# A change to a kernel

A Trainium2 kernel in raw Bass. Each change is traced through the code before it is run; then its result is given, and at the end why.

## The inputs

The reference program's inputs, by name, type and shape:

~~~text
L0_attn_x: float32 [16, 512, 256]
L0_attn_Wr: float32 [256, 256]
L0_attn_Wk: float32 [256, 256]
L0_attn_Wv: float32 [256, 256]
L0_attn_Wo: float32 [256, 256]
L0_attn_W1: float32 [1024, 256]
L0_attn_b1: float32 [1024]
L0_attn_W2: float32 [256, 1024]
L0_attn_b2: float32 [256]
L0_attn_ln1_g: float32 [256]
L0_attn_ln1_b: float32 [256]
L0_attn_ln2_g: float32 [256]
L0_attn_ln2_b: float32 [256]
L0_ffn_We: float32 [8, 256, 256]
L0_ffn_be: float32 [8, 256]
L0_ffn_Wg: float32 [256, 8]
L0_ffn_bg: float32 [8]
~~~

## The kernel

This version passes the check below. Parts that the changes do not touch are left out, as marked.

~~~python
from contextlib import ExitStack
import concourse.bass as bass
from concourse import mybir
F32 = mybir.dt.float32
F32R = mybir.dt.float32r
U32 = mybir.dt.uint32
ALU = mybir.AluOpType
ACT = mybir.ActivationFunctionType
P = 128
B, T, D, F, E = 16, 512, 256, 1024, 8
STEPS = 16
N = STEPS * B
CHUNKS = T // STEPS
TILES = N // P
DK = D // P
FK = F // P
RKV_TILES = 3 * DK
EPS = 1e-5
THRESHOLD = 2.0
DECAY = 0.9
COL_H1 = RKV_TILES * B
COL_H2 = COL_H1 + FK * B
COLS = COL_H2 + DK * B
LAG_X = -2
LAG_RKV = -1
LAG_Y = 1
LAG_S = 3
LAG_Z = 5
LAG_M = 6
LAG_F = 7
LIF_BEATS = CHUNKS + 4
FIRST_STEADY = LAG_F
UNROLL = 4
STEADY_TURNS = (CHUNKS - 1 + LAG_RKV + 1 - FIRST_STEADY) // UNROLL
FIRST_DRAIN = FIRST_STEADY + UNROLL * STEADY_TURNS
LAST_FULL = CHUNKS - 1 + LAG_Y
LAST_BEAT = CHUNKS - 1 + LAG_F
C_B1, C_B2, C_G1, C_BE1 = 0, FK, FK + DK, FK + 2 * DK
C_BG = C_BE1 + DK
C_IOTA = C_BG + TILES * E
C_ID = C_IOTA + E
C_G2 = C_ID + P
C_BE2 = C_G2 + D
C_BEXP = C_BE2 + D
C_ALL = C_BEXP + D
PIECE = DK * D
PIECE0 = DK * (D + E)
W1_PIECES = DK * F // PIECE
W2_PIECES = FK * D // PIECE
PIECES = W1_PIECES + W2_PIECES + E
RAW_SLOTS = 4
ROW_HH, ROW_LH, ROW_HL = 0, 32, 64
STACK = ROW_HL + E
STEADY = dict(y=(0, 1, 2, 3, 4), z_sum=5, spikes_h1=7, fin_sum=5,
              gate=(6, 7, 8, 9, 12, 13, 14, 14, 15, 16, 18, 20), add_e0=(18, 22),
              ln1_sum=7, ln1_stats=(8, 9), ln1_aggr=10, ln1_norm=13,
              ln2_stats=(11, 12), ln2_aggr=13, ln2_scale=(16, 17), ln2_add=19,
              ln3_stats=20, ln3_aggr=21, ln3_shift=24, x3_low=30,
              fin_stats=25, fin_aggr=26, fin_shift=28)
FILL = dict(z_sum=-1, y=(-1,) * 5, spikes_h1=-1, fin_sum=-1,
            gate=(4, 5, 6, 7, 9, 10, 10, 11, 12, 13, 17, 18), add_e0=(14, 15),
            ln1_sum=2, ln1_stats=(3, 4), ln1_aggr=5, ln1_norm=9,
            ln2_stats=(0, 1), ln2_aggr=2, ln2_scale=(6, 7), ln2_add=8,
            ln3_stats=9, ln3_aggr=10, ln3_shift=16, x3_low=31,
            fin_stats=25, fin_aggr=26, fin_shift=31)
DRAIN = dict(z_sum=-1, y=(-1,) * 5, spikes_h1=-1, fin_sum=-1,
             gate=(-1, 0, 1, 2, 3, 4, 5, 6, 6, 7, 12, 13), add_e0=(11, 12),
             ln1_sum=-1, ln1_stats=(-1, -1), ln1_aggr=-1, ln1_norm=4,
             ln2_stats=(0, 1), ln2_aggr=2, ln2_scale=(2, 5), ln2_add=8,
             ln3_stats=9, ln3_aggr=10, ln3_shift=14, x3_low=26,
             fin_stats=16, fin_aggr=17, fin_shift=22)
class Beat:
    def __init__(self, k, turn=None):
        self.k, self.turn = k, turn
    @property
    def edge(self):
        return self.turn is None and (self.k < FIRST_STEADY or self.k > LAST_FULL)
    @property
    def halves(self):
        return self.turn is None and self.k < LAG_Z
    def value(self, per, lag, add=0):
        n = per * (self.k - lag) + add
        return n if self.turn is None else self.turn * (UNROLL * per) + n
    def has(self, lag):
        return self.turn is not None or 0 <= self.k - lag < CHUNKS + (lag == LAG_X)
    def lif(self):
        return self.turn is not None or 0 <= self.k < LIF_BEATS
    def chunk(self, lag):
        return self.value(1, lag)
    def slot(self, lag, slots):
        return (self.k - lag) % slots
    def fills(self, add=0):
        if self.turn is not None:
            return self.turn * (UNROLL * 8) + 8 * self.k - 4 + add
        done = lambda lag: min(max(self.k - lag, 0), CHUNKS)
        return 3 * done(LAG_RKV) + 4 * done(LAG_Y) + done(LAG_S) + add
    def w2_fills(self):
        return self.fills(-4 if self.turn is not None or Beat(self.k - 1).has(LAG_Y) else 0)
    def loads(self, lag, slots):
        n = 16 * ((self.k - lag) // slots + 1)
        return n if self.turn is None else self.turn * (16 * UNROLL // slots) + n
def some(n):
    return not isinstance(n, int) or n > 0
def build(nc, x_T, x_tok, w_rkv, w_o, w_1, w_2, w_e0, w_e, consts, out):
    with ExitStack() as ctx:
        def sb(name, shape, dt=F32):
            return ctx.enter_context(nc.sbuf_tensor(name, shape, dt))
        def sem(name):
            return ctx.enter_context(nc.semaphore(name))
# ... lines 110 to 124 left out
        U = sb("U", [P, 2, STEPS, COLS])
        V = sb("V", [P, COLS])
# ... lines 127 to 136 left out
        s1 = sb("s1", [P, FK, N], F32R)
        z = sb("z", [P, DK, N])
        xb = sb("xb", [P, TILES, D])
        w = sb("w", [P, TILES, D])
        x3 = sb("x3", [P, TILES, D])
        x3_hi, x3_lo = sb("x3_hi", [P, 2, DK, N], F32R), sb("x3_lo", [P, 2, DK, N], F32R)
        term = sb("term", [P, RAW_SLOTS, PIECE0])
        psum_terms = sb("psum_terms", [P, TILES, D])
        acc = sb("acc", [P, 2, TILES, D])
        res = sb("res", [P, TILES, D])
        logit = sb("logit", [P, TILES, E])
        top = sb("top", [P, TILES, 8])
        top_at = sb("top_at", [P, TILES, 8], U32)
        top_atf = sb("top_atf", [P, TILES, 2])
# ... lines 151 to 161 left out
        ps_proj = ctx.enter_context(nc.psum_tensor("ps_proj", [P, 2, 2, N], F32))
        ps_attn = ctx.enter_context(nc.psum_tensor("ps_attn", [P, 2, 256], F32))
        ps_zx = ctx.enter_context(nc.psum_tensor("ps_zx", [P, 2, 256], F32))
        ps_e0 = ctx.enter_context(nc.psum_tensor("ps_e0", [P, TILES, 512], F32))
        ps_e = ctx.enter_context(nc.psum_tensor("ps_e", [P, 2, TILES, D], F32))
# ... lines 167 to 176 left out
        out_stored = sem("out_stored")
# ... lines 178 to 185 left out
        ln2_steps, ln3_steps = sem("ln2_steps"), sem("ln3_steps")
        x3T_done, x3_hi_ready, x3_lo_ready = sem("x3T_done"), sem("x3_hi_ready"), sem("x3_lo_ready")
        rstd_ready = [sem(f"rstd_ready{i}") for i in range(4)]
        e0_done, expert_done = sem("e0_done"), sem("expert_done")
        gate_steps, gexp_ready = sem("gate_steps"), sem("gexp_ready")
        gateT_done, gateT_ready, bias_done = sem("gateT_done"), sem("gateT_ready"), sem("bias_done")
        e0_added, term_ready, sum_steps = sem("e0_added"), sem("term_ready"), sem("sum_steps")
        fin_steps, x3_ready, res_ready = sem("fin_steps"), sem("x3_ready"), sem("res_ready")
        dve_waited, pool_waited = sem("dve_waited"), sem("pool_waited")
        Y_STEPS, LN1_STEPS, LN2_STEPS, LN3_STEPS, GATE_STEPS, FIN_STEPS, SUM_STEPS = 7, 7, 8, 5, 17, 6, 7
        GATES_DONE = 15
        def pieces_of(p):
            if p < W1_PIECES:
                s = slice(p * PIECE, (p + 1) * PIECE)
                return w_1[:, s], w1_hi[:, s], w1_lo[:, s], PIECE
            p -= W1_PIECES
            if p < W2_PIECES:
                s = slice(p * PIECE, (p + 1) * PIECE)
                return w_2[:, s], w2_hi[:, s], w2_lo[:, s], PIECE
            p -= W2_PIECES
            if p == 0:
                return w_e0, we0_hi[:, :], we0_lo[:, :], PIECE0
            return w_e[p - 1], we_hi[:, p - 1, :], we_lo[:, p - 1, :], PIECE
        def pieces_in(k):
            per = {-1: range(0, 4), 0: range(4, 8), 1: range(8, 11), 2: range(11, 14), 3: range(14, 16)}
            return per.get(k, range(0))
        def run_beats(eng, beat):
            for k in range(LAG_X, FIRST_STEADY):
                beat(Beat(k))
            with eng.Fori(0, STEADY_TURNS) as turn:
                for u in range(UNROLL):
                    beat(Beat(FIRST_STEADY + u, turn))
            for k in range(FIRST_DRAIN, LAST_BEAT + 1):
                beat(Beat(k))
        block = ctx.enter_context(nc.Block())
        @block.sync
        def _(sp):
            def load_xt(b):
                if some(b.value(1, LAG_X + 1)):
                    sp.wait_ge(x_lo_ready, b.value(1, LAG_X + 1))
                s = b.slot(LAG_X, 2)
                sp.dma_start(xt[:, s], x_T[b.chunk(LAG_X)]).then_inc(xt_loaded[s], 16)
            def beat(b):
                if b.has(LAG_X):
                    load_xt(b)
                if b.turn is None and b.k == LAG_X:
                    for f in range(3):
                        sp.dma_start(wrkv_raw[:, f, :], w_rkv[f]).then_inc(wrkv_loaded[f], 16)
                    sp.dma_start(cst[:], consts).then_inc(consts_loaded, 16)
                    sp.dma_start(wo[:], w_o).then_inc(wo_loaded, 16)
                if b.turn is None:
                    for p in pieces_in(b.k):
                        src, _, _, n = pieces_of(p)
                        if some(p - RAW_SLOTS + 1):
                            sp.wait_ge(split_lo, p - RAW_SLOTS + 1)
                        sp.dma_start(term[:, p % RAW_SLOTS, 0:n], src).then_inc(raw_loaded[p % RAW_SLOTS], 16)
                if b.has(LAG_Y - 1):
                    if some(b.value(LN1_STEPS, LAG_Y, 1)):
                        sp.wait_ge(ln1_steps, b.value(LN1_STEPS, LAG_Y, 1))
                    sp.dma_start(xa[:], x_tok[b.chunk(LAG_Y - 1)]).then_inc(xa_loaded, 16)
                if b.has(LAG_Z - 1):
                    if some(b.value(LN2_STEPS, LAG_Z, LN2_STEPS)):
                        sp.wait_ge(ln2_steps, b.value(LN2_STEPS, LAG_Z, LN2_STEPS))
                    sp.dma_start(xb[:], x_tok[b.chunk(LAG_Z - 1)]).then_inc(xb_loaded, 16)
            run_beats(sp, beat)
        @block.tensor
        def _(pe):
            def split_product(dst, parts):
                mm, n = None, 3 * len(parts)
                i = 0
                for a_hi, a_lo, b_hi, b_lo in parts:
                    for lhs, rhs in ((a_hi, b_hi), (a_lo, b_hi), (a_hi, b_lo)):
                        mm = pe.matmul(dst, lhs, rhs, start=(i == 0), stop=(i == n - 1))
                        i += 1
                return mm
            def proj_bank(b, fill):
                if some(b.fills(fill - 1)):
                    pe.wait_ge(proj_read, b.fills(fill - 1))
                base = b.fills() if b.turn is None else 0
                return (base + fill) % 2
# ... lines 266 to 272 left out
                    def cols(k):
                        c = k * D + e * P
                        return slice(c, c + P)
# ... lines 276 to 279 left out
            def attn(b):
                pe.wait_ge(y_steps, b.value(Y_STEPS, LAG_Y, Y_STEPS))
                if some(b.value(DK, LAG_Y)):
                    pe.wait_ge(x1_ready, b.value(DK, LAG_Y))
                if some(b.value(1, LAG_M)):
                    pe.wait_ge(gateT_ready, b.value(1, LAG_M))
                for j in range(TILES):
                    for k in range(DK):
                        mm = pe.matmul(ps_attn[:, j, :], y[:, k * N + j * P:k * N + (j + 1) * P],
                                       wo[:, k, :], start=(k == 0), stop=(k == DK - 1))
                mm.then_inc(attn_done, 1)
            def transpose4(dst, src_tile, done):
                for i in range(2):
                    for j in range(2):
                        mm = pe.transpose(dst[:, i, j * P:(j + 1) * P], src_tile(i, j), ident)
                mm.then_inc(done, 1)
            def w2(b, fill):
                bank = proj_bank(b, fill)
                pe.wait_ge(s1_ready, b.value(1, LAG_S, 1))
                for e in range(DK):
                    for ft in range(FK):
                        for part, wp in enumerate((w2_hi, w2_lo)):
                            c = ft * D + e * P
                            mm = pe.matmul(ps_proj[:, bank, e, :], wp[:, c:c + P], s1[:, ft, :],
                                           start=(ft == 0 and part == 0), stop=(ft == FK - 1 and part == 1))
                mm.then_inc(proj_filled, 1)
# ... lines 306 to 308 left out
                    def cols(k, e):
                        c = k * F + (2 * f + e) * P
                        return slice(c, c + P)
# ... lines 312 to 324 left out
            def x3_tile(b, lag, k, j):
                s = b.slot(lag, 2)
                return x3_hi[:, s, k, j * P:(j + 1) * P], x3_lo[:, s, k, j * P:(j + 1) * P]
            def expert0(b):
                pe.wait_ge(x3_lo_ready, b.value(1, LAG_M, 1))
                if some(b.value(2, LAG_M)):
                    pe.wait_ge(e0_added, b.value(2, LAG_M))
                for j in range(TILES):
                    mm = split_product(ps_e0[:, j, 0:D + E],
                                       [(*x3_tile(b, LAG_M, k, j), we0_hi[:, k * (D + E):(k + 1) * (D + E)],
                                         we0_lo[:, k * (D + E):(k + 1) * (D + E)]) for k in range(DK)])
                mm.then_inc(e0_done, 1)
            def expert(b, e):
                if some(b.value(E - 1, LAG_M, e - 2)):
                    pe.wait_ge(term_ready, b.value(E - 1, LAG_M, e - 2))
                bank = (b.slot(LAG_M, 2) * (E - 1) + e - 1) % 2
                for j in range(TILES):
                    mm = split_product(ps_e[:, bank, j, :],
                                       [(*x3_tile(b, LAG_M, k, j), we_hi[:, e - 1, k * D:(k + 1) * D],
                                         we_lo[:, e - 1, k * D:(k + 1) * D]) for k in range(DK)])
                mm.then_inc(expert_done, 1)
            def gates_T(b):
                pe.wait_ge(gate_steps, b.value(GATE_STEPS, LAG_M, GATE_STEPS))
                for j in range(TILES):
                    mm = pe.transpose(ps_attn[0:STACK, j, 0:P], gate_parts[:, j, :].bitcast(F32), ident)
                mm.then_inc(gateT_done, 1)
            def biases(b):
                pe.wait_ge(gateT_ready, b.value(1, LAG_M, 1))
                if b.has(LAG_Z):
                    pe.wait_ge(x3_lo_ready, b.value(1, LAG_Z, 1))
                if b.turn is None and b.k == LAG_M:
                    pe.wait_ge(bias_lo_ready, 1)
                for j in range(TILES):
                    mm = pe.matmul(ps_zx[:, j, :], gate_T[:, j, :], bias_stack[:], start=True, stop=True)
                mm.then_inc(bias_done, 1)
            def z_T(b):
                pe.wait_ge(z_ready, b.value(2, LAG_Z, 2))
                if b.has(LAG_F):
                    pe.wait_ge(fin_steps, b.value(FIN_STEPS, LAG_F, 1))
                transpose4(ps_zx, lambda j, k: z[:, k, j * P:(j + 1) * P], zT_done)
            def beat(b):
                edge = b.edge
                if b.has(LAG_Z) and edge and b.k < FIRST_STEADY:
                    z_T(b)
                if b.has(LAG_M) and b.k > LAG_M:
                    expert0(b)
                if b.has(LAG_Z) and edge and b.k > FIRST_STEADY:
                    z_T(b)
                if b.has(LAG_RKV) and not edge:
                    rkv(b, 0)
                if b.has(LAG_Y):
                    if b.turn is None and b.k == LAG_Y:
                        pe.wait_ge(wo_loaded, 16)
                        pe.wait_ge(consts_loaded, 16)
                    attn(b)
                if b.has(LAG_Z) and not edge:
                    z_T(b)
                if b.has(LAG_M) and b.k == LAG_M:
                    pe.wait_ge(split_lo, PIECES)
                    expert0(b)
                fill = 0
                if b.has(LAG_RKV):
                    for f in range(3):
                        if f or edge:
                            rkv(b, f)
                    fill += 3
                if b.has(LAG_S):
                    if b.turn is None and b.k == LAG_S:
                        pe.wait_ge(split_lo, W1_PIECES + W2_PIECES)
                    w2(b, fill)
                    fill += 1
                if b.has(LAG_Y):
                    pe.wait_ge(ln1_steps, b.value(LN1_STEPS, LAG_Y, LN1_STEPS))
                    transpose4(ps_attn, lambda k, j: x1n[:, j, k * P:(k + 1) * P], x1T_done)
                if b.has(LAG_M):
                    for e in (1, 2, 3):
                        expert(b, e)
                if b.has(LAG_Y):
                    if b.turn is None and b.k == LAG_Y:
                        pe.wait_ge(split_lo, W1_PIECES)
                    w1(b, fill)
                if b.has(LAG_M):
                    expert(b, 4)
                if b.has(LAG_Z):
                    pe.wait_ge(x3_ready, b.value(1, LAG_Z, 1))
                    transpose4(ps_zx, lambda k, j: x3[:, j, k * P:(k + 1) * P], x3T_done)
                if b.has(LAG_M):
                    gates_T(b)
                    for e in (5, 6, 7):
                        expert(b, e)
                    biases(b)
            run_beats(pe, beat)
        @block.scalar
        def _(act):
            def copy(out_, in_):
                return nc.scalar.activation(out_, in_, ACT.Identity)
            def to_lif(b, fill, col, tiles, bias):
# ... lines 422 to 425 left out
                if bias is None:
                    v = dst[:, :, col:col + tiles * B].rearrange("p t (g b) -> p g t b", b=B)
                    copy(v, ps_proj[:, bank, 0:tiles, :].rearrange("p g (t b) -> p g t b", b=B)).then_inc(proj_read, 1)
                    return
                for e in range(tiles):
                    last = nc.scalar.activation(dst[:, :, col + e * B:col + (e + 1) * B],
                                                ps_proj[:, bank, e, :].rearrange("p (t b) -> p t b", b=B),
                                                ACT.Identity, bias=cst[:, bias + e:bias + e + 1])
                last.then_inc(proj_read, 1)
            def read_x1(b):
                slot = b.slot(LAG_Y, 4)
# ... lines 437 to 443 left out
                        read_expert(b, 1)
                    for dst, done in ((x1_hi[:], x1_hi_ready), (x1[:, slot], x1_ready)):
                        nc.scalar.activation(dst[:, k, :], ps_attn[:, k, :], ACT.Identity,
                                             bias=cst[:, C_BE1 + k:C_BE1 + k + 1],
                                             scale=cst[:, C_G1 + k:C_G1 + k + 1]).then_inc(done, 1)
            def read_expert(b, e):
                slot = (e - 1) % RAW_SLOTS
                act.wait_ge(expert_done, b.value(E - 1, LAG_M, e))
                if e < RAW_SLOTS:
                    if some(b.value(SUM_STEPS, LAG_F, 1)):
                        act.wait_ge(sum_steps, b.value(SUM_STEPS, LAG_F, e + RAW_SLOTS - 1))
                elif e > RAW_SLOTS:
                    act.wait_ge(sum_steps, b.value(SUM_STEPS, LAG_M, max(e - RAW_SLOTS - 1, 1)))
                if e == 1:
                    act.wait_ge(gate_steps, b.value(GATE_STEPS, LAG_M, GATES_DONE))
                bank = (b.slot(LAG_M, 2) * (E - 1) + e - 1) % 2
                for j in range(TILES):
                    last = nc.scalar.activation(term[:, slot, j * D:(j + 1) * D], ps_e[:, bank, j, :],
                                                ACT.Identity, scale=gate[:, b.slot(LAG_M, 2), j, e:e + 1])
                last.then_inc(term_ready, 1)
            def split_x(b):
                act.wait_ge(xt_loaded[b.slot(LAG_X, 2)], b.loads(LAG_X, 2))
                if b.has(LAG_RKV):
                    act.wait_ge(proj_filled, b.fills(3))
                copy(x_hi[:], xt[:, b.slot(LAG_X, 2)]).then_inc(x_hi_ready, 1)
            def normalised(ln, dst, src):
                for j in range(TILES):
                    last = nc.scalar.activation(dst[:, j, :], src[:, j, :], ACT.Identity,
                                                bias=shift[ln][:, j:j + 1], scale=rstd[ln][:, j:j + 1])
                return last
            def norm_x3(b):
                act.wait_ge(ln3_steps, b.value(LN3_STEPS, LAG_Z, LN3_STEPS))
                if b.has(LAG_M):
                    act.wait_ge(e0_added, b.value(2, LAG_M, 2))
                if some(b.value(1, LAG_Z)):
                    act.wait_ge(x3T_done, b.value(1, LAG_Z))
                normalised(2, x3, w).then_inc(x3_ready, 1)
            def beat(b):
# ... lines 482 to 484 left out
                if b.has(LAG_RKV):
                    if b.has(LAG_Y):
                        act.wait_ge(y_steps, b.value(Y_STEPS, LAG_Y, Y_STEPS))
                    for f in range(3):
                        to_lif(b, f, 2 * f * B, 2, None)
                    fill += 3
                if b.has(LAG_M):
                    act.wait_ge(gate_steps, b.value(GATE_STEPS, LAG_M, 7))
                    nc.scalar.activation(gexp[:], gdiff[:], ACT.Exp).then_inc(gexp_ready, 1)
                if b.has(LAG_S):
# ... lines 495 to 523 left out
                if b.has(LAG_Z):
                    act.wait_ge(x3T_done, b.value(1, LAG_Z, 1))
                    if some(b.value(E - 1, LAG_Z + 2, E - 1)):
                        act.wait_ge(expert_done, b.value(E - 1, LAG_Z + 2, E - 1))
                    copy(x3_hi[:, b.slot(LAG_Z, 2)], ps_zx[:]).then_inc(x3_hi_ready, 1)
                if b.has(LAG_M):
                    act.wait_ge(gateT_done, b.value(1, LAG_M, 1))
# ... lines 531 to 542 left out
                if b.has(LAG_F):
                    act.wait_ge(fin_steps, b.value(FIN_STEPS, LAG_F, FIN_STEPS))
                    normalised(3, res, res).then_inc(res_ready, 1)
                    act.wait_ge(res_ready, b.value(1, LAG_F, 1))
                    act.dma_start(out[b.chunk(LAG_F)], res[:]).then_inc(out_stored, 16)
                if b.turn is None:
                    for p in pieces_in(b.k):
                        _, hi, _, n = pieces_of(p)
                        act.wait_ge(raw_loaded[p % RAW_SLOTS], 16 * (p // RAW_SLOTS + 1))
                        copy(hi, term[:, p % RAW_SLOTS, 0:n]).then_inc(split_hi, 1)
            run_beats(act, beat)
            act.wait_ge(out_stored, 16 * CHUNKS)
        @block.vector
        def _(dve):
            v = nc.vector
            def spikes_view(slot, tile, tiles):
                return U[:, slot, :, tile * B:(tile + tiles) * B]
# ... lines 560 to 563 left out
                def membrane(t):
                    if some(before + 2 * t):
                        dve.wait_ge(done, before + 2 * t)
                    v.scalar_tensor_tensor(out=U[:, s, t, c0:c1], in0=V[:, c0:c1], scalar=0.5,
                                           in1=U[:, s, t, c0:c1], op0=ALU.mult, op1=ALU.add).then_inc(done, 1)
                def reset(t):
                    dve.wait_ge(done, before + 2 * t + 1)
                    u = U[:, s, t, c0:c1]
                    v.scalar_tensor_tensor(out=V[:, c0:c1], in0=u, scalar=THRESHOLD, in1=u,
                                           op0=ALU.is_lt, op1=ALU.mult).then_inc(done, 1)
                return membrane, reset
            def after(sem_, per, lag, b, n):
                dve.wait_ge(sem_, b.value(per, lag, n))
            def plain(b):
                if b.turn is not None:
                    dve.sem_inc(dve_waited, 1)
            def z_sum(b, k):
                if k == 0:
                    if some(b.value(1, LAG_Z)):
                        dve.wait_ge(zT_done, b.value(1, LAG_Z))
                    dve.wait_ge(x1_ready, b.value(DK, LAG_Z, DK))
                s2 = U[:, (b.k - 1) % 2, :, COL_H2 + k * B:COL_H2 + (k + 1) * B]
                v.scalar_tensor_tensor(out=z[:, k, :].rearrange("p (t b) -> p t b", b=B), in0=s2,
                                       scalar=THRESHOLD,
                                       in1=x1[:, b.slot(LAG_Z, 4), k, :].rearrange("p (t b) -> p t b", b=B),
                                       op0=ALU.is_ge, op1=ALU.add).then_inc(z_ready, 1)
# ... lines 590 to 619 left out
            def bn_stats(ln, j, src, steps):
                v.bn_stats(stats[ln][:, j, :], src).then_inc(steps, 1)
            def bn_aggr(b, ln, steps, per, lag, done):
                after(steps, per, lag, b, done)
                plain(b)
                for j in range(TILES):
                    v.bn_aggr(mv[ln][:, j, :], stats[ln][:, j, :]).then_inc(steps, 1)
            def normalise(b, ln, dst, src, steps, lag):
                dve.wait_ge(rstd_ready[ln], b.value(2, lag, 2))
                for j in range(TILES):
                    v.tensor_scalar(dst[:, j, :], src[:, j, :], mv[ln][:, j, 0:1], rstd[ln][:, j:j + 1],
                                    ALU.subtract, ALU.mult).then_inc(steps, 1)
            def mean_shift(b, ln, steps, lag):
                dve.wait_ge(rstd_ready[ln], b.value(2, lag, 2))
                v.scalar_tensor_tensor(out=shift[ln][:], in0=mv[ln][:, :, 0], scalar=-1.0, in1=rstd[ln][:],
                                       op0=ALU.mult, op1=ALU.mult).then_inc(steps, 1)
            def ln1_sum(b):
                dve.wait_ge(attn_done, b.value(1, LAG_Y, 1))
                dve.wait_ge(xa_loaded, b.value(16, LAG_Y, 16))
                if some(b.value(1, LAG_Y)):
                    dve.wait_ge(x1T_done, b.value(1, LAG_Y))
                v.tensor_tensor(x1n[:], xa[:], ps_attn[:], ALU.add).then_inc(ln1_steps, 1)
            def ln2_scale(b, j):
                if j == 0 and some(b.value(1, LAG_Z)):
                    dve.wait_ge(x3_ready, b.value(1, LAG_Z))
                v.scalar_tensor_tensor(out=w[:, j, :], in0=ps_zx[:, j, :], scalar=mv[1][:, j, 0:1],
                                       in1=ln2_gain, op0=ALU.subtract, op1=ALU.mult).then_inc(ln2_steps, 1)
            def ln2_add(b, j):
                v.scalar_tensor_tensor(out=w[:, j, :], in0=w[:, j, :], scalar=rstd[1][:, j:j + 1],
                                       in1=xb[:, j, :], op0=ALU.mult, op1=ALU.add).then_inc(ln2_steps, 1)
            def x3_low(b):
                dve.wait_ge(x3_hi_ready, b.value(1, LAG_Z, 1))
                s = b.slot(LAG_Z, 2)
                if some(b.value(E - 1, LAG_Z + 2, E - 1)):
                    dve.wait_ge(expert_done, b.value(E - 1, LAG_Z + 2, E - 1))
                v.tensor_tensor(x3_lo[:, s], ps_zx[:], x3_hi[:, s].bitcast(F32),
                                ALU.subtract).then_inc(x3_lo_ready, 1)
            def gate_stage(b, step):
                gslot = b.slot(LAG_M, 2)
                chain = lambda n: after(gate_steps, GATE_STEPS, LAG_M, b, n)
                if step == 0:
                    dve.wait_ge(e0_done, b.value(1, LAG_M, 1))
                    v.tensor_tensor(logit[:], ps_e0[:, :, D:D + E],
                                    cst[:, C_BG:C_BG + TILES * E].rearrange("p (j e) -> p j e", e=E),
                                    ALU.add).then_inc(gate_steps, 1)
                if step == 1:
                    chain(1)
                    plain(b)
                    for j in range(TILES):
                        v.max(top[:, j, :], logit[:, j, :]).then_inc(gate_steps, 1)
                if step == 2:
                    chain(3)
# ... lines 672 to 680 left out
                if step == 4:
                    dve.wait_ge(gexp_ready, b.value(1, LAG_M, 1))
                    v.tensor_scalar(gden[:], gexp[:], 1.0, None, ALU.add).then_inc(gate_steps, 1)
                if step == 5:
                    chain(8)
# ... lines 686 to 689 left out
                if step in (7, 8):
                    chain(10)
                    if step == 7:
                        if some(b.value(E - 1, LAG_M + 2, E - 1)):
                            dve.wait_ge(term_ready, b.value(E - 1, LAG_M + 2, E - 1))
                        if some(b.value(1, LAG_M + 2, 1)):
                            dve.wait_ge(gateT_done, b.value(1, LAG_M + 2, 1))
# ... lines 697 to 700 left out
                if step == 9:
                    chain(14)
                    v.tensor_tensor(gate[:, gslot], gate[:, gslot], gate_b[:], ALU.add).then_inc(gate_steps, 1)
                if step == 10:
                    chain(GATES_DONE)
                    if some(b.value(1, LAG_M)):
                        dve.wait_ge(gateT_done, b.value(1, LAG_M))
                    for row in (ROW_HH, ROW_HL):
                        last = v.tensor_copy(gate_parts[:, :, row:row + E], gate[:, gslot])
                    last.then_inc(gate_steps, 1)
                if step == 11:
                    chain(GATES_DONE + 1)
                    v.tensor_tensor(gate_parts[:, :, ROW_LH:ROW_LH + E], gate[:, gslot],
                                    gate_parts[:, :, 0:E].bitcast(F32), ALU.subtract).then_inc(gate_steps, 1)
            def add_e0(b, j):
                if j == 0:
                    dve.wait_ge(gate_steps, b.value(GATE_STEPS, LAG_M, GATES_DONE))
                    if some(b.value(SUM_STEPS, LAG_M + 1)):
                        dve.wait_ge(sum_steps, b.value(SUM_STEPS, LAG_M + 1))
                v.scalar_tensor_tensor(out=acc[:, b.slot(LAG_M, 2), j, :], in0=ps_e0[:, j, 0:D],
                                       scalar=gate[:, b.slot(LAG_M, 2), j, 0:1], in1=x3[:, j, :],
                                       op0=ALU.mult, op1=ALU.add).then_inc(e0_added, 1)
            def fin_stage(b, step):
                chain = lambda n: after(fin_steps, FIN_STEPS, LAG_F, b, n)
                if step == 0:
                    dve.wait_ge(bias_done, b.value(1, LAG_F, 1))
                    dve.wait_ge(e0_added, b.value(2, LAG_F, 2))
                    v.tensor_tensor(acc[:, b.slot(LAG_F, 2)], acc[:, b.slot(LAG_F, 2)], ps_zx[:], ALU.add).then_inc(fin_steps, 1)
                if step == 1:
                    dve.wait_ge(sum_steps, b.value(SUM_STEPS, LAG_F, SUM_STEPS))
                    for j in range(TILES):
                        bn_stats(3, j, res[:, j, :], fin_steps)
                if step == 2:
                    bn_aggr(b, 3, fin_steps, FIN_STEPS, LAG_F, 3)
                if step == 3:
                    mean_shift(b, 3, fin_steps, LAG_F)
            def side(b, slot):
                at = STEADY if not b.edge else FILL if b.k < FIRST_STEADY else DRAIN
                if b.has(LAG_Z):
                    if slot == at["z_sum"]:
                        z_sum(b, 0)
                        z_sum(b, 1)
# ... lines 743 to 793 left out
                    for j in range(TILES):
                        if slot == at["add_e0"][j]:
                            add_e0(b, j)
                if b.has(LAG_Z) and slot == at["ln3_shift"]:
                    mean_shift(b, 2, ln3_steps, LAG_Z)
                if b.has(LAG_F):
                    if slot == at["fin_stats"]:
                        fin_stage(b, 1)
                    if slot == at["fin_aggr"]:
                        fin_stage(b, 2)
                if b.has(LAG_Z) and slot == at["x3_low"]:
                    x3_low(b)
                if b.has(LAG_F) and slot == at["fin_shift"]:
                    fin_stage(b, 3)
            def lif_columns(b):
                if b.turn is not None:
                    return 0, COLS
                has = [0 <= b.k - lag < CHUNKS for lag in (0, 2, 4)]
                edges = [0, COL_H1, COL_H2, COLS]
                return edges[has.index(True)], edges[3 - has[::-1].index(True)]
            def spikes_h1(b):
                if some(b.w2_fills()):
                    dve.wait_ge(proj_filled, b.w2_fills())
                v.tensor_scalar(s1[:].rearrange("p f (t b) -> p t f b", b=B),
                                U[:, (b.k - 1) % 2, :, COL_H1:COL_H2].rearrange("p t (f b) -> p t f b", b=B),
                                THRESHOLD, None, ALU.is_ge).then_inc(s1_ready, 1)
            def beat(b):
                if 0 < b.k <= LIF_BEATS:
                    dve.wait_ge(lif, b.value(2 * STEPS, 0))
                side(b, -1)
                if b.lif():
                    c0, c1 = lif_columns(b)
                    if some(b.fills()):
                        dve.wait_ge(proj_read, b.fills())
                    mid = (c0 + c1) // 2 if b.halves else c0
                    membrane, reset = lif_part(b, mid, c1, False)
                    if b.halves:
                        membrane_half, reset_half = lif_part(b, c0, mid, True)
                    for t in range(STEPS):
                        if b.halves:
                            membrane_half(t)
                        membrane(t)
                        side(b, 2 * t)
                        if b.halves:
                            reset_half(t)
                        reset(t)
                        side(b, 2 * t + 1)
                else:
                    for slot in range(2 * STEPS):
                        side(b, slot)
# ... lines 844 to 860 left out
        def _(pool):
            g = nc.gpsimd
            def plain(b):
                if b.turn is not None:
                    pool.sem_inc(pool_waited, 1)
            def reciprocal_std(b, ln, steps, per, lag, done):
                pool.wait_ge(steps, b.value(per, lag, done))
                plain(b)
                g.tensor_scalar(veps[ln][:], mv[ln][:, :, 1], EPS, None, ALU.add).then_inc(rstd_ready[ln], 1)
                pool.wait_ge(rstd_ready[ln], b.value(2, lag, 1))
                g.tensor_tensor(rstd[ln][:], veps[ln][:], neg_half[:], ALU.pow).then_inc(rstd_ready[ln], 1)
            def split_x(b):
                pool.wait_ge(x_hi_ready, b.value(1, LAG_X, 1))
                g.tensor_tensor(x_lo[:], xt[:, b.slot(LAG_X, 2)], x_hi[:].bitcast(F32),
                                ALU.subtract).then_inc(x_lo_ready, 1)
            def add_term(b, lag, e):
                pool.wait_ge(term_ready, b.value(E - 1, lag, e))
                if e == 2:
                    if some(b.value(SUM_STEPS, lag)):
                        pool.wait_ge(sum_steps, b.value(SUM_STEPS, lag))
                    first = term[:, 0, 0:PIECE]
                else:
                    pool.wait_ge(sum_steps, b.value(SUM_STEPS, lag, e - 2))
                    first = psum_terms[:].rearrange("p j d -> p (j d)")
                g.tensor_tensor(psum_terms[:].rearrange("p j d -> p (j d)"), first,
                                term[:, (e - 1) % RAW_SLOTS, 0:PIECE], ALU.add).then_inc(sum_steps, 1)
            def add_all(b):
                pool.wait_ge(sum_steps, b.value(SUM_STEPS, LAG_F, SUM_STEPS - 1))
                pool.wait_ge(fin_steps, b.value(FIN_STEPS, LAG_F, 1))
                if some(b.value(16, LAG_F)):
                    pool.wait_ge(out_stored, b.value(16, LAG_F))
                g.tensor_tensor(res[:], acc[:, b.slot(LAG_F, 2)], psum_terms[:], ALU.add).then_inc(sum_steps, 1)
            def add_bias(b):
                if b.turn is None:
                    pool.wait_ge(consts_loaded, 16)
                pool.wait_ge(xb_loaded, b.value(16, LAG_Z, 16))
                for j in range(TILES):
                    last = g.tensor_tensor(xb[:, j, :], xb[:, j, :], ln2_bias, ALU.add)
                last.then_inc(xb_ready, 1)
            def split_x1(b):
                for k in range(DK):
                    pool.wait_ge(x1_ready, b.value(DK, LAG_Y, k + 1))
                    g.tensor_tensor(x1_lo[:, k, :], x1[:, b.slot(LAG_Y, 4), k, :], x1_hi[:, k, :].bitcast(F32),
                                    ALU.subtract).then_inc(x1_lo_ready, 1)
            def beat(b):
                has_y, has_z, has_m, has_f = (b.has(lag) for lag in (LAG_Y, LAG_Z, LAG_M, LAG_F))
                if b.edge:
                    if has_z:
                        add_bias(b)
                    if has_f:
                        for e in (4, 5, 6, 7):
                            add_term(b, LAG_F, e)
                else:
                    add_bias(b)
                    add_term(b, LAG_F, 4)
                if has_y:
                    reciprocal_std(b, 0, ln1_steps, LN1_STEPS, LAG_Y, 5)
                if has_z:
                    reciprocal_std(b, 1, ln2_steps, LN2_STEPS, LAG_Z, 4)
                if b.edge:
                    if has_y:
                        split_x1(b)
                    if has_f:
                        add_all(b)
                else:
                    add_term(b, LAG_F, 5)
                    add_term(b, LAG_F, 6)
                    split_x1(b)
                    add_term(b, LAG_F, 7)
                    add_all(b)
                if has_z:
                    reciprocal_std(b, 2, ln3_steps, LN3_STEPS, LAG_Z, 4)
                if not b.edge:
                    add_term(b, LAG_M, 2)
                if has_f:
                    reciprocal_std(b, 3, fin_steps, FIN_STEPS, LAG_F, 5)
                if has_m:
                    if b.edge:
                        add_term(b, LAG_M, 2)
                    add_term(b, LAG_M, 3)
                if b.has(LAG_X):
                    split_x(b)
                if b.turn is None:
                    for p in pieces_in(b.k):
                        _, hi, lo, n = pieces_of(p)
                        pool.wait_ge(split_hi, p + 1)
                        g.tensor_tensor(lo, term[:, p % RAW_SLOTS, 0:n], hi.bitcast(F32),
                                        ALU.subtract).then_inc(split_lo, 1)
            g.memset(neg_half[:], -0.5).then_inc(pool_set, 1)
            pool.wait_ge(pool_set, 1)
            run_beats(pool, beat)
def kernel(**inputs):
# ... lines 953 to 968 left out
        wide(np.arange(E, dtype=np.float32)), np.eye(P, dtype=np.float32),
# ... lines 970 to 984 left out
    for name in arrays:
        arrays[name] = np.ascontiguousarray(arrays[name])
        args.append(nc.dram_tensor(name, arrays[name].shape, F32, kind="ExternalInput").ap())
    out = nc.dram_tensor("out", (CHUNKS, P, TILES, D), F32, kind="ExternalOutput").ap()
# ... lines 989 to 993 left out
~~~

## The check

Each version is built for the chip and then run in the instruction-level simulator with its race detector on. The run must end, and the outputs must be finite and agree with the reference within bounds. A version can fail by a data race, a semaphore race, a deadlock, NaN or inf, wrong values, a read of memory that it has not written, or a refusal by the build. The simulator fills memory that was never written with NaN and refuses most reads of bytes that still belong to an earlier tile. The race detector takes semaphore waits and drains, with what follows from them, as order. Queue order serves between TensorE's matmuls and transposes, except in the row-tile case below; on another engine it does not order a compute instruction's write after an earlier compute instruction's read, whatever the distance. It also counts as data races, when nothing orders them, two engines on one PSUM bank and 32-partition quadrant, reads included; two matmuls from different row tiles of one tiling mode into one bank and quadrant; and two Pool instructions in which different Q7 cores both read or both write the same 16 partitions, the cores being counted from each operand's start partition. A wait on an engine's compute instruction covers its earlier compute instructions. Most reads of SBUF or PSUM bytes last written under another tensor's name are refused, padding included.

## Change 1, to the kernel above

~~~diff
--- before.py
+++ after.py
@@ -49,6 +49,7 @@
 W2_PIECES = FK * D // PIECE
 PIECES = W1_PIECES + W2_PIECES + E
 RAW_SLOTS = 4
+TERM_SLOTS = E - 2
 ROW_HH, ROW_LH, ROW_HL = 0, 32, 64
 STACK = ROW_HL + E
 STEADY = dict(y=(0, 1, 2, 3, 4), z_sum=5, spikes_h1=7, fin_sum=5,
@@ -56,19 +57,19 @@
               ln1_sum=7, ln1_stats=(8, 9), ln1_aggr=10, ln1_norm=13,
               ln2_stats=(11, 12), ln2_aggr=13, ln2_scale=(16, 17), ln2_add=19,
               ln3_stats=20, ln3_aggr=21, ln3_shift=24, x3_low=30,
-              fin_stats=25, fin_aggr=26, fin_shift=28)
+              fin_add=24, fin_stats=25, fin_aggr=26, fin_shift=28)
 FILL = dict(z_sum=-1, y=(-1,) * 5, spikes_h1=-1, fin_sum=-1,
             gate=(4, 5, 6, 7, 9, 10, 10, 11, 12, 13, 17, 18), add_e0=(14, 15),
             ln1_sum=2, ln1_stats=(3, 4), ln1_aggr=5, ln1_norm=9,
             ln2_stats=(0, 1), ln2_aggr=2, ln2_scale=(6, 7), ln2_add=8,
             ln3_stats=9, ln3_aggr=10, ln3_shift=16, x3_low=31,
-            fin_stats=25, fin_aggr=26, fin_shift=31)
+            fin_add=24, fin_stats=25, fin_aggr=26, fin_shift=31)
 DRAIN = dict(z_sum=-1, y=(-1,) * 5, spikes_h1=-1, fin_sum=-1,
              gate=(-1, 0, 1, 2, 3, 4, 5, 6, 6, 7, 12, 13), add_e0=(11, 12),
              ln1_sum=-1, ln1_stats=(-1, -1), ln1_aggr=-1, ln1_norm=4,
              ln2_stats=(0, 1), ln2_aggr=2, ln2_scale=(2, 5), ln2_add=8,
              ln3_stats=9, ln3_aggr=10, ln3_shift=14, x3_low=26,
-             fin_stats=16, fin_aggr=17, fin_shift=22)
+             fin_add=15, fin_stats=16, fin_aggr=17, fin_shift=22)
 class Beat:
     def __init__(self, k, turn=None):
         self.k, self.turn = k, turn
@@ -140,8 +141,8 @@
         w = sb("w", [P, TILES, D])
         x3 = sb("x3", [P, TILES, D])
         x3_hi, x3_lo = sb("x3_hi", [P, 2, DK, N], F32R), sb("x3_lo", [P, 2, DK, N], F32R)
-        term = sb("term", [P, RAW_SLOTS, PIECE0])
-        psum_terms = sb("psum_terms", [P, TILES, D])
+        term = sb("term", [P, TERM_SLOTS, PIECE0])
+        odd_sum = sb("odd_sum", [P, 2, TILES, D])
         acc = sb("acc", [P, 2, TILES, D])
         res = sb("res", [P, TILES, D])
         logit = sb("logit", [P, TILES, E])
@@ -189,10 +190,12 @@
         e0_done, expert_done = sem("e0_done"), sem("expert_done")
         gate_steps, gexp_ready = sem("gate_steps"), sem("gexp_ready")
         gateT_done, gateT_ready, bias_done = sem("gateT_done"), sem("gateT_ready"), sem("bias_done")
-        e0_added, term_ready, sum_steps = sem("e0_added"), sem("term_ready"), sem("sum_steps")
+        e0_added, term_ready = sem("e0_added"), sem("term_ready")
+        even_added, odd_added = sem("even_added"), sem("odd_added")
         fin_steps, x3_ready, res_ready = sem("fin_steps"), sem("x3_ready"), sem("res_ready")
         dve_waited, pool_waited = sem("dve_waited"), sem("pool_waited")
-        Y_STEPS, LN1_STEPS, LN2_STEPS, LN3_STEPS, GATE_STEPS, FIN_STEPS, SUM_STEPS = 7, 7, 8, 5, 17, 6, 7
+        Y_STEPS, LN1_STEPS, LN2_STEPS, LN3_STEPS, GATE_STEPS, FIN_STEPS = 7, 7, 8, 5, 17, 7
+        ADDED = 16 * (E // 2 - 1)
         GATES_DONE = 15
         def pieces_of(p):
             if p < W1_PIECES:
@@ -447,18 +450,20 @@
                                              bias=cst[:, C_BE1 + k:C_BE1 + k + 1],
                                              scale=cst[:, C_G1 + k:C_G1 + k + 1]).then_inc(done, 1)
             def read_expert(b, e):
-                slot = (e - 1) % RAW_SLOTS
                 act.wait_ge(expert_done, b.value(E - 1, LAG_M, e))
-                if e < RAW_SLOTS:
-                    if some(b.value(SUM_STEPS, LAG_F, 1)):
-                        act.wait_ge(sum_steps, b.value(SUM_STEPS, LAG_F, e + RAW_SLOTS - 1))
-                elif e > RAW_SLOTS:
-                    act.wait_ge(sum_steps, b.value(SUM_STEPS, LAG_M, max(e - RAW_SLOTS - 1, 1)))
+                if e == 1:
+                    dst = odd_sum[:, b.slot(LAG_M, 2)].rearrange("p j d -> p (j d)")
+                    if some(b.value(FIN_STEPS, LAG_M + 1)):
+                        act.wait_ge(fin_steps, b.value(FIN_STEPS, LAG_M + 1))
+                else:
+                    dst = term[:, e - 2, 0:PIECE]
+                    if some(b.value(ADDED, LAG_M + 1, 16 * (e // 2))):
+                        act.wait_ge(odd_added if e % 2 else even_added, b.value(ADDED, LAG_M + 1, 16 * (e // 2)))
                 if e == 1:
                     act.wait_ge(gate_steps, b.value(GATE_STEPS, LAG_M, GATES_DONE))
                 bank = (b.slot(LAG_M, 2) * (E - 1) + e - 1) % 2
                 for j in range(TILES):
-                    last = nc.scalar.activation(term[:, slot, j * D:(j + 1) * D], ps_e[:, bank, j, :],
+                    last = nc.scalar.activation(dst[:, j * D:(j + 1) * D], ps_e[:, bank, j, :],
                                                 ACT.Identity, scale=gate[:, b.slot(LAG_M, 2), j, e:e + 1])
                 last.then_inc(term_ready, 1)
             def split_x(b):
@@ -715,8 +720,8 @@
             def add_e0(b, j):
                 if j == 0:
                     dve.wait_ge(gate_steps, b.value(GATE_STEPS, LAG_M, GATES_DONE))
-                    if some(b.value(SUM_STEPS, LAG_M + 1)):
-                        dve.wait_ge(sum_steps, b.value(SUM_STEPS, LAG_M + 1))
+                    if some(b.value(FIN_STEPS, LAG_M + 1)):
+                        dve.wait_ge(fin_steps, b.value(FIN_STEPS, LAG_M + 1))
                 v.scalar_tensor_tensor(out=acc[:, b.slot(LAG_M, 2), j, :], in0=ps_e0[:, j, 0:D],
                                        scalar=gate[:, b.slot(LAG_M, 2), j, 0:1], in1=x3[:, j, :],
                                        op0=ALU.mult, op1=ALU.add).then_inc(e0_added, 1)
@@ -724,15 +729,23 @@
                 chain = lambda n: after(fin_steps, FIN_STEPS, LAG_F, b, n)
                 if step == 0:
                     dve.wait_ge(bias_done, b.value(1, LAG_F, 1))
-                    dve.wait_ge(e0_added, b.value(2, LAG_F, 2))
-                    v.tensor_tensor(acc[:, b.slot(LAG_F, 2)], acc[:, b.slot(LAG_F, 2)], ps_zx[:], ALU.add).then_inc(fin_steps, 1)
+                    dve.wait_ge(term_ready, b.value(E - 1, LAG_F, E - 1))
+                    last_term = term[:, E - 3, 0:PIECE].rearrange("p (j d) -> p j d", j=TILES)
+                    v.tensor_tensor(last_term, last_term, ps_zx[:], ALU.add).then_inc(fin_steps, 1)
                 if step == 1:
-                    dve.wait_ge(sum_steps, b.value(SUM_STEPS, LAG_F, SUM_STEPS))
+                    dve.wait_ge(even_added, b.value(ADDED, LAG_F, ADDED))
+                    dve.wait_ge(odd_added, b.value(ADDED, LAG_F, ADDED))
+                    if some(b.value(16, LAG_F)):
+                        dve.wait_ge(out_stored, b.value(16, LAG_F))
+                    v.tensor_tensor(res[:], acc[:, b.slot(LAG_F, 2)], odd_sum[:, b.slot(LAG_F, 2)],
+                                    ALU.add).then_inc(fin_steps, 1)
+                if step == 2:
+                    chain(2)
                     for j in range(TILES):
                         bn_stats(3, j, res[:, j, :], fin_steps)
-                if step == 2:
-                    bn_aggr(b, 3, fin_steps, FIN_STEPS, LAG_F, 3)
                 if step == 3:
+                    bn_aggr(b, 3, fin_steps, FIN_STEPS, LAG_F, 4)
+                if step == 4:
                     mean_shift(b, 3, fin_steps, LAG_F)
             def side(b, slot):
                 at = STEADY if not b.edge else FILL if b.k < FIRST_STEADY else DRAIN
@@ -797,14 +810,16 @@
                 if b.has(LAG_Z) and slot == at["ln3_shift"]:
                     mean_shift(b, 2, ln3_steps, LAG_Z)
                 if b.has(LAG_F):
+                    if slot == at["fin_add"]:
+                        fin_stage(b, 1)
                     if slot == at["fin_stats"]:
-                        fin_stage(b, 1)
+                        fin_stage(b, 2)
                     if slot == at["fin_aggr"]:
-                        fin_stage(b, 2)
+                        fin_stage(b, 3)
                 if b.has(LAG_Z) and slot == at["x3_low"]:
                     x3_low(b)
                 if b.has(LAG_F) and slot == at["fin_shift"]:
-                    fin_stage(b, 3)
+                    fin_stage(b, 4)
             def lif_columns(b):
                 if b.turn is not None:
                     return 0, COLS
@@ -873,23 +888,22 @@
                 pool.wait_ge(x_hi_ready, b.value(1, LAG_X, 1))
                 g.tensor_tensor(x_lo[:], xt[:, b.slot(LAG_X, 2)], x_hi[:].bitcast(F32),
                                 ALU.subtract).then_inc(x_lo_ready, 1)
-            def add_term(b, lag, e):
+            def add_even(b, lag, e):
                 pool.wait_ge(term_ready, b.value(E - 1, lag, e))
                 if e == 2:
-                    if some(b.value(SUM_STEPS, lag)):
-                        pool.wait_ge(sum_steps, b.value(SUM_STEPS, lag))
-                    first = term[:, 0, 0:PIECE]
+                    pool.wait_ge(e0_added, b.value(2, lag, 2))
                 else:
-                    pool.wait_ge(sum_steps, b.value(SUM_STEPS, lag, e - 2))
-                    first = psum_terms[:].rearrange("p j d -> p (j d)")
-                g.tensor_tensor(psum_terms[:].rearrange("p j d -> p (j d)"), first,
-                                term[:, (e - 1) % RAW_SLOTS, 0:PIECE], ALU.add).then_inc(sum_steps, 1)
-            def add_all(b):
-                pool.wait_ge(sum_steps, b.value(SUM_STEPS, LAG_F, SUM_STEPS - 1))
-                pool.wait_ge(fin_steps, b.value(FIN_STEPS, LAG_F, 1))
-                if some(b.value(16, LAG_F)):
-                    pool.wait_ge(out_stored, b.value(16, LAG_F))
-                g.tensor_tensor(res[:], acc[:, b.slot(LAG_F, 2)], psum_terms[:], ALU.add).then_inc(sum_steps, 1)
+                    pool.wait_ge(even_added, b.value(ADDED, lag, 16 * (e // 2 - 1)))
+                g.dma_start(acc[:, b.slot(lag, 2)].rearrange("p j d -> p (j d)"), term[:, e - 2, 0:PIECE],
+                            accum_op=ALU.add).then_inc(even_added, 16)
+            def add_odd(b, lag, e):
+                pool.wait_ge(term_ready, b.value(E - 1, lag, e))
+                if e > 3:
+                    pool.wait_ge(odd_added, b.value(ADDED, lag, 16 * (e // 2 - 1)))
+                if e == E - 1:
+                    pool.wait_ge(fin_steps, b.value(FIN_STEPS, lag, 1))
+                g.dma_start(odd_sum[:, b.slot(lag, 2)].rearrange("p j d -> p (j d)"), term[:, e - 2, 0:PIECE],
+                            accum_op=ALU.add).then_inc(odd_added, 16)
             def add_bias(b):
                 if b.turn is None:
                     pool.wait_ge(consts_loaded, 16)
@@ -904,40 +918,29 @@
                                     ALU.subtract).then_inc(x1_lo_ready, 1)
             def beat(b):
                 has_y, has_z, has_m, has_f = (b.has(lag) for lag in (LAG_Y, LAG_Z, LAG_M, LAG_F))
-                if b.edge:
-                    if has_z:
-                        add_bias(b)
-                    if has_f:
-                        for e in (4, 5, 6, 7):
-                            add_term(b, LAG_F, e)
-                else:
+                if has_f:
+                    add_even(b, LAG_F, 4)
+                    add_odd(b, LAG_F, 5)
+                if has_z:
                     add_bias(b)
-                    add_term(b, LAG_F, 4)
                 if has_y:
                     reciprocal_std(b, 0, ln1_steps, LN1_STEPS, LAG_Y, 5)
+                if has_f:
+                    add_even(b, LAG_F, 6)
                 if has_z:
                     reciprocal_std(b, 1, ln2_steps, LN2_STEPS, LAG_Z, 4)
-                if b.edge:
-                    if has_y:
-                        split_x1(b)
-                    if has_f:
-                        add_all(b)
-                else:
-                    add_term(b, LAG_F, 5)
-                    add_term(b, LAG_F, 6)
+                if has_f:
+                    add_odd(b, LAG_F, 7)
+                if has_y:
                     split_x1(b)
-                    add_term(b, LAG_F, 7)
-                    add_all(b)
                 if has_z:
                     reciprocal_std(b, 2, ln3_steps, LN3_STEPS, LAG_Z, 4)
-                if not b.edge:
-                    add_term(b, LAG_M, 2)
+                if has_m:
+                    add_even(b, LAG_M, 2)
                 if has_f:
-                    reciprocal_std(b, 3, fin_steps, FIN_STEPS, LAG_F, 5)
+                    reciprocal_std(b, 3, fin_steps, FIN_STEPS, LAG_F, 6)
                 if has_m:
-                    if b.edge:
-                        add_term(b, LAG_M, 2)
-                    add_term(b, LAG_M, 3)
+                    add_odd(b, LAG_M, 3)
                 if b.has(LAG_X):
                     split_x(b)
                 if b.turn is None:
~~~

### Trace

1. Hunks in order.
   - `TERM_SLOTS = 6`, and `fin_add` slots 24, 24 and 15.
   - `term` goes from 4 to 6 slots. `psum_terms` becomes `odd_sum` with two slots.
   - `sum_steps` becomes `even_added` and `odd_added`. FIN_STEPS goes from 6 to 7. ADDED = 16*3 = 48.
   - `read_expert` sends e=1 to `odd_sum` and e=2..7 to `term[:, e-2]`, with new waits.
   - `add_e0` waits on `fin_steps`.
   - `fin_stage` step 0 adds `ps_zx` into term slot 5, step 1 forms `res`, and the later steps move up by one.
   - `side` calls the five stages.
   - Pool `add_term`/`add_all` become accumulating DMAs `add_even`/`add_odd`, and the Pool beat order is rewritten.

2. Space. `term` grows by 2*528*4 = 4224 bytes and `odd_sum` by 2048 over `psum_terms`, 6272 bytes per partition in all. The full total cannot be formed because allocations are left out. U is 2*16*256*4 = 32 KiB.

3. Are the DMA operands legal? `g.dma_start(..., accum_op=ALU.add)` runs from GpSimd, and the Trainium skill's DMA page ties accumulation to that engine. Both sides are fp32 SBUF, 128 partitions by 512 elements, with no element named twice. The operands are legal.

4. FIN_STEPS count per chunk: step 0 gives 1, `res` gives 2, two `bn_stats` give 4, two `bn_aggr` give 6, the shift gives 7. `bn_aggr` waits 4, Pool `reciprocal_std(b, 3, ..., 6)` waits 6, `norm` waits 7. The counts agree.

5. First writes. `acc` slot: `add_e0` writes it, and `pool.wait_ge(e0_added, b.value(2, lag, 2))` precedes the e=2 DMA. `odd_sum` slot: ACT writes it at e=1, and the wait for term 3 on the same ACT semaphore covers that earlier instruction. Term slots 4 and 5 are written by ACT at e=6 and e=7. Raw weight pieces use `p % RAW_SLOTS`, slots 0 to 3, and are finished before `pe.wait_ge(split_lo, PIECES)` lets the first expert run. No unwritten read appears.

6. Is a term slot overwritten under a DMA? For chunk c, ACT waits for 48*(c-1)+16*(e//2). For e=2 and c=1 that is 16, the DMA of chunk 0's e=2; for e=7 it is 48 on `odd_added`. Each names the DMA that read that slot. The in-place add into slot 5 waits on `term_ready` 7 per chunk, and `add_odd` for e=7 waits on `fin_steps` 1 of that chunk. Data order holds if the counts mean what they say.

7. Reuse of the double slots. `add_e0` and e=1 for chunk c wait for `fin_steps` 7*(c-1), which covers chunks 0 to c-2, the last user of the same slot. `res` is rewritten after `out_stored` 16*c. The buffers close.

8. What do the counts mean? The skill says that two in-flight DMAs sharing a semaphore can together meet a wait meant for one. So each chain must have one DMA outstanding. Inside a chunk: e=4 waits for 16, e=6 waits for 32; e=5 and e=7 do the same on `odd_added`. Closed within a chunk; the chunk boundary remains.

9. Odd boundary, beat k=8: F chunk 1, M chunk 2. `add_odd(b, LAG_F, 7)` is issued, later `reciprocal_std(b, 3, ...)` waits for `fin_steps` 7+6 = 13. DVE reaches that only after `dve.wait_ge(odd_added, ...)` for 48+48 = 96. `add_odd(b, LAG_M, 3)` follows that wait in the Pool stream. Only one odd DMA is in flight.

10. Even boundary, same beat. `add_even(b, LAG_F, 6)` raises `even_added` from 80 to 96. Then Pool passes `reciprocal_std` 1, `add_odd` 7, `split_x1`, `reciprocal_std` 2, and issues `add_even(b, LAG_M, 2)`, which raises it from 96 to 112. Its own waits are `term_ready` 7*2+2 = 16 and `e0_added` 6. Neither is on `even_added`. The `reciprocal_std` 3 that saved the odd chain comes one line after it.

11. Does a transitive wait order them? The DVE wait `even_added >= 96` sits in `fin_add`, slot 24. `e0_added` 6 comes from `add_e0` at slots 18 and 22, both earlier. `ln3_steps` 4 comes from `ln3_aggr` at slot 21, also earlier. `fin_steps` 1 for e=7 comes from slot 5. In DRAIN, `add_e0` is at 11 and 12, `ln3_aggr` at 10, `fin_add` at 15: the same order.

12. ACT side: for `term_ready` 16, `read_expert` e=2 of chunk 2 waits for `even_added` 48+16 = 64, which is chunk 1's e=2. Its e=6 wait on 96 comes later. ACT's beat is partly left out, but its wait for `fin_steps` 7 in F cannot precede e=2: that needs `rstd_ready[3]`, which Pool produces after the e=2 DMA. The printed lines thus give no order.

13. Consequence. With `even_added` at 80, the e=6 DMA of chunk 1 and the e=2 DMA of chunk 2 can both be in flight. The DVE wait for 96 can be met by increments from either, and then `res` may read `acc` before e=6 has landed. The same holds from beat 7 (F chunk 0, M chunk 1, wait for 48). The skill says issue order on one queue does not order completions. The data bytes differ (`acc` slots 1 and 0), so the direct fault is the ambiguous wait.

14. Deadlock elsewhere? Pool's early e=4 and e=5 need terms read in the previous beat, and e=7 needs slot 5's `fin_steps`. DVE at slot 24 needs e=6 and e=7, issued before any Pool wait on later DVE slots. In DRAIN, step 0 runs at slot -1, before the e=7 issue. No cycle appears in the printed lines.

15. Weighing. The first fault met is the `even_added` boundary: a wait that two unordered DMAs can meet, from the first steady beat. A possible data race on `acc` follows from the same hole but second. The forecast is a semaphore race; the doubt is whether the detector counts two DMAs of one Pool queue as ordered increments.

Verdict before the run: it fails with a semaphore race (chance of passing: 30 in 100).

### Result

The version failed with a semaphore race.

~~~text
SemaphoreRace: DVE (I-6203) waits for semaphore $157 even_added >= 48, which can be met by Pool (I-8300) (incremented it to 48) and also by Pool (I-8341) (incremented it to 64): on hardware the wait may pass after either.
~~~

## Trying a fix

Steps 10 and 13 found this fault. Beat 7 is the message's case: DVE I-6203 wants chunk 0's `even_added` 48, Pool I-8300 is its e=6 DMA, and I-8341 is chunk 1's e=2 DMA, raising the count to 64.

~~~diff
--- before.py
+++ after.py
@@ -892,4 +892,6 @@
                 pool.wait_ge(term_ready, b.value(E - 1, lag, e))
                 if e == 2:
+                    if some(b.value(ADDED, lag)):
+                        pool.wait_ge(even_added, b.value(ADDED, lag))
                     pool.wait_ge(e0_added, b.value(2, lag, 2))
                 else:
~~~

For chunk c the e=2 DMA now follows all 48*c counted increments, so neither the DVE wait nor the ACT wait can be met by it early. The first chunk asks for 0 and skips the wait. The awaited e=6 DMA is issued earlier in the same Pool beat, so no cycle appears. No count or space changes. The odd chain already has its order through `fin_steps`. The remaining risk is a hidden fault in the left-out lines. Chance of passing: 84 in 100.

The patched version passed the check.

The run confirms that the wait for 48 per earlier chunk, the only edit, removes the reported race and that no other fault shows in the check; the patched version was not run on a chip. It cures the fault. It gives up the overlap of e=2 with the previous chunk's e=6 and holds Pool until that DMA has landed. Issuing `add_even(b, LAG_M, 2)` after `reciprocal_std(b, 3, ...)` should give the same order without a new wait, as step 9 shows for e=3; that was not run.

## Why change 1 failed

The Trainium skill's DMA page decides it: two DMAs in flight on one semaphore can together fill a wait, since each of 16 engines posts its own +1. From 32, ten increments of e=6 and six of e=2 make 48. A chip could therefore be harmed; the waits that Pool makes between the two issues may make it rare (not run). Before the change `add_term` at e=2 waited for `sum_steps` 7 per earlier chunk; the change dropped that wait.

The trace in hindsight. The forecast was right. Steps 10 to 12 decided it and hold: no wait that the e=2 DMA makes, direct or transitive, covers the previous chunk's e=6. Step 13 named the wait that was reported. Step 12 rested partly on ACT's left-out beat, and step 14's deadlock claim covered the printed lines alone. The result settles step 15's doubt: one Pool queue does not order two DMA increments for the detector. Step 15's second fault, `res` reading `acc` early, is gone in the patched version, because e=2 cannot start before the earlier chunk's increments are complete.

To carry over. When compute steps become DMAs that share one counting semaphore, check at the boundary between chunks, too, that each DMA whose increment a wait does not count is ordered after that wait, or after the full increments that the wait counts. DMAs that every such wait counts together may be in flight at once, as far as the semaphore goes.
